# A change to a kernel

A Trainium2 kernel in raw Bass. Each change is traced through the code before it is run; then its result is given, and at the end why.

## The inputs

From the reference program:

~~~python
kernel_name = 'mk_gnn_preln_d4_gnn_r32_7fdc14'
~~~

The reference program's inputs, by name, type and shape:

~~~text
x: float32 [3125, 128]
src: int32 [53125]
dst: int32 [53125]
edge_type_8: int32 [53125]
edge_weight: float32 [53125]
L0_gnn_W1: float32 [128, 128]
L0_gnn_W2: float32 [128, 128]
L0_gnn_a_s: float32 [128]
L0_gnn_a_t: float32 [128]
L1_gnn_weight: float32 [4, 128, 128]
L1_gnn_w_comp: float32 [8, 4]
L1_gnn_root_weight: float32 [128, 128]
L1_gnn_bias: float32 [128]
L2_gnn_W1: float32 [128, 128]
L2_gnn_b1: float32 [128]
L2_gnn_g1: float32 [128]
L2_gnn_be1: float32 [128]
L2_gnn_W2: float32 [128, 128]
L2_gnn_b2: float32 [128]
L2_gnn_g2: float32 [128]
L2_gnn_be2: float32 [128]
L3_gnn_Wq1: float32 [128, 128]
L3_gnn_bq1: float32 [128]
L3_gnn_Wk1: float32 [128, 128]
L3_gnn_bk1: float32 [128]
L3_gnn_Wv1: float32 [128, 128]
L3_gnn_bv1: float32 [128]
L3_gnn_We1: float32 [1, 128]
L3_gnn_Ws1: float32 [128, 128]
L3_gnn_bs1: float32 [128]
L3_gnn_Wq2: float32 [128, 128]
L3_gnn_bq2: float32 [128]
L3_gnn_Wk2: float32 [128, 128]
L3_gnn_bk2: float32 [128]
L3_gnn_Wv2: float32 [128, 128]
L3_gnn_bv2: float32 [128]
L3_gnn_We2: float32 [1, 128]
L3_gnn_Ws2: float32 [128, 128]
L3_gnn_bs2: float32 [128]
~~~

## The kernel

This version passes the check below. Parts that the changes do not touch are left out, as marked.

~~~python
import concourse.bass as bass
from concourse import mybir
from contextlib import ExitStack
class Tally:
    def __init__(self, sem):
        self.sem, self.n, self.at = sem, 0, None
    def enter(self, i, per):
        self.at = (i, per, self.n)
    def leave(self, trips):
        _, per, start = self.at
        self.n, self.at = start + per * trips, None
    def leave_iteration(self):
        assert self.n - self.at[2] == self.at[1], (self.n - self.at[2], self.at[1])
    def step(self, instruction):
        instruction.then_inc(self.sem, 1)
        self.n += 1
        return self.value()
    def value(self):
        return self.n if self.at is None else self.at[0] * self.at[1] + self.n
def gnn_stack_kernel(nc, A, out):
    f32, bf16, i32, u32 = mybir.dt.float32, mybir.dt.bfloat16, mybir.dt.int32, mybir.dt.uint32
    ALU, ACT, AX = mybir.AluOpType, mybir.ActivationFunctionType, mybir.AxisListType
    ds = bass.ds
    N, D = A["x"].shape
    E = A["src"].shape[0]
    P = 128
    TPG, GPC = 4, 8
    TPC = TPG * GPC
    NCH = -(-E // (P * TPC))
    T = NCH * TPC
    EP = T * P
    NB = 2 * -(-(N + P) // (2 * P))
    NP = NB * P
    NPAIR = NB // 2
    NG = NCH * GPC
    SPAN = TPG * P
    R1, R2, R3 = (P * t + 1 for t in range(1, TPG))
    assert TPG == 4 and R1 * R2 * R3 < 1 << 24
    QS = 2
    FREE = GPC
    LRING = 9
    AHEAD = 4
    ONE = 8
    HEADS, HD = 4, D // 4
    NREL, NBASE = A["L1_gnn_w_comp"].shape
    BIG = 1e30
    EPS = 1e-5
    LASTROWS = N - (N // P) * P
    FULLB = N // P
    assert NP % NCH == 0 and NCH * TPC * P - E < P and TPC * HEADS == P
    ctx = ExitStack()
    with ctx:
        ctx.enter_context(nc.allow_non_contiguous_dma(reason="columns of a few vectors, and one value for each window"))
        def sb(name, shape, dt=f32):
            return ctx.enter_context(nc.sbuf_tensor(name, shape, dt))
        def sem(name):
            return ctx.enter_context(nc.semaphore(name))
        def dram(name, shape, dt=f32):
            return nc.dram_tensor(name, shape, dt).ap()
# ... lines 60 to 76 left out
        iota_j = sb("iota_window", [P, P])
        zeros_w = sb("zero_weights", [P, P], bf16)
        neg_iota_p = sb("minus_partition", [P, 1])
        ones_row = sb("ones_row", [1, P])
# ... lines 81 to 95 left out
        nbI = sb("shared_node", [1, NCH], i32)
        Sb = sb("edge_node_onehot", [P, GPC, TPG, P])
        prod = sb("query_key_products", [P, 2, TPG * D])
        msg = sb("messages", [P, 2, TPG, D])
        STa = sb("window_distance", [P, 2, TPG * P], bf16)
        ST = sb("node_edge_onehot", [P, 2, TPG * P])
# ... lines 102 to 113 left out
        SF = sb("tile_forward_max", [1, HEADS, TPC + 1])
# ... lines 115 to 152 left out
        ring4 = ring[:].rearrange("p (t w) -> p t w", w=2 * D)
        stage = Sb[:].rearrange("p g t j -> p (g t j)")
        stage2 = [stage[:, 0:1024], stage[:, 1024:2048]]
        hdT = vbuf[:, 0:NP]
        lrows = ring[:, 0:LRING * TPG * D].rearrange("p (t w) -> p t w", w=D)
        dinvT = ring[:, LRING * TPG * D:LRING * TPG * D + NP]
        W1nat, W2nat, g1nat, g2nat = (prod[:, 0, m * D:(m + 1) * D] for m in range(4))
        node_work = STa[:].rearrange("p k n -> p (k n)").bitcast(f32)
        stats, mv, exN2 = (node_work[:, NB * a:NB * (a + n)].rearrange("p (b n) -> p b n", n=n)
                           for a, n in ((0, 6), (6, 2), (8, 8)))
        extblk = msg[0:8, 0, 0:2, :]
        tmpA = msg[:, 1, 0:2, :]
        blk2 = prod[:, 0, 0:2 * P].rearrange("p (k n) -> p k n", n=P)
        basisW = prod[:, 1, :].rearrange("p (b d) -> p b d", d=D)
# ... lines 167 to 176 left out
        dst_rel = numT[0:TPC, NCH * P:2 * NCH * P].rearrange("q (c p) -> q c p", p=P)
        drow_out = msg[0:TPC].rearrange("p a t d -> p (a t d)").bitcast(bf16)[:, 0:NCH * P].rearrange("q (c p) -> q c p", p=P)
        wx = hT[:].rearrange("p (b d) -> p b d", d=D)
        QX = [ctx.enter_context(nc.psum_tensor(f"QX{i}", [P, TPG, 256], f32)) for i in range(2)]
        NU = [ctx.enter_context(nc.psum_tensor(f"NU{i}", [P, 512], f32)) for i in range(2)]
        MID = ctx.enter_context(nc.psum_tensor("MID", [P, 512], f32))
        MTB = ctx.enter_context(nc.psum_tensor("MTB", [P, 512], f32))
        EX = [MID, MTB]
        QXf = [q[:].rearrange("p t w -> p (t w)") for q in QX]
        names = """spans_ready consts_ready edges_zeroed edges_loaded dst_copied pads_stored dst_loaded x_zeroed x_loaded
            weights_in1  lanes_ready lanesT_ready  drow_stored pen_stored pen_loaded idx_ready
            wT_ready wT_used wmul_ready prep_done src_ready
            dve act_own pool_own
            k_used v_kept rows_used
            drow_in0 drow_in1 st_ready expand_done prod_done qwe_kept
            alpha_ready xT_ready scans_ready rows_ready rowscan_ready cols_ready M_ready MT_ready am_ready
            delta_ready fac_psum ident_ready wprep_done we_ready r0_ready tab_kept rescaled gsum_done lin_used p_ready fac_ready msg_ready s_ready nu_ready nu_used factors_ready
            zeroed stats_ready sqrt_done norm_ready h_row hT_psum hT_block tab_psum staged stored0 stored1
            gcn_pre_psum gcn_pre_used
# ... lines 196 to 198 left out
        S = {n: sem(n) for n in names}
        gathered = [sem(f"gathered{g}") for g in range(GPC)]
        lgathered = [sem(f"linear_gathered{g}") for g in range(LRING)]
        qwin_in = [sem(f"qwin_in{g}") for g in range(GPC)]
        NDL = 16 * (3 * HEADS + 3)
        STORES = [2, 1, 1, 1, 2, 2]
        NWEIGHTS = 6 + 2 * 10 + 4 + 6
        PER = {False: 8, True: 14}
        SBASE = [0, 4 * NG, 5 * NG, NG, 2 * NG, 3 * NG]
        STB = [16 + 16 * NPAIR * sum(STORES[:n + 1]) for n in range(6)]
        block = ctx.enter_context(nc.Block())
        ATT = [dict(k=0, H=1, table=att0_d, width=132, win=q0_d, ww=4, v0=0),
               dict(k=1, H=HEADS, table=kv_d, width=2 * D, win=q_d, ww=132, v0=D),
               dict(k=2, H=HEADS, table=kv_d, width=2 * D, win=q_d, ww=132, v0=D)]
        LIN = [dict(k=0, table=rel_d, idx=relI), dict(k=1, table=gcn_d, idx=srcI), dict(k=2, table=gcn_d, idx=srcI)]
        ORDER = ["att0", "lin0", "lin1", "lin2", "att1", "att2"]
# ... lines 215 to 217 left out
        def _(sp):
# ... lines 219 to 254 left out
            def store_tables(n, parts):
                with sp.Fori(0, NPAIR) as i:
                    for k in range(2):
                        sp.wait_ge(S["staged"], ONE + 2 * NPAIR * n + 2 * i + k + 1)
                        for m, (table, width, off) in enumerate(parts):
                            ins = sp.dma_start(table[ds((2 * i + k) * P, P), :], stage2[k][:, off:off + width])
                            ins.then_inc(S[f"stored{k}"], 16)
            def attention_inputs(a):
# ... lines 263 to 291 left out
        def _(pool):
# ... lines 293 to 303 left out
            pool.memset(pe8[:], 1.0)
            pool.memset(zeros_w[:], 0.0)
            for q in range(2):
                pool.memset(WeH8[q][:], 0.0)
# ... lines 308 to 328 left out
            def linear_gathers(n, p):
                pool.wait_ge(S["stored0"], STB[n])
                pool.wait_ge(S["stored1"], STB[n])
                for k in range(NG):
                    K = NG * p["k"] + k
                    if k >= LRING:
                        pool.wait_ge(S["rows_used"], K - LRING + 1)
                    for t in range(TPG):
                        pool.indirect_dma_start(
                            out=lrows[:, TPG * (K % LRING) + t, :], out_offset=None, in_=p["table"],
                            in_offset=bass.IndirectOffsetOnAxis(ap=p["idx"][:, TPG * k + t:TPG * k + t + 1].bitcast(u32), axis=0)
                        ).then_inc(lgathered[K % LRING], 16)
            pool.wait_ge(S["idx_ready"], 2)
            attention_gathers(0, ATT[0], ("v_kept",), (0,))
# ... lines 343 to 347 left out
        def _(act):
# ... lines 349 to 354 left out
            def load(dst, src):
                act.dma_start(dst, src).then_inc(S["weights_in1"], 16)
# ... lines 357 to 376 left out
            SC = HD ** -0.5
# ... lines 378 to 391 left out
            def deviations(m):
                act.wait_ge(S["stats_ready"], m + 1)
                act.activation(rstd[:], mv[:, :, 1], ACT.Sqrt, bias=eps_t[:]).then_inc(S["sqrt_done"], 1)
            def normed_blocks(i, k, m):
                act.wait_ge(S["hT_psum"], ONE + NB * m + 2 * i + k - 1)
                act.activation(hrow[:, k, :], xN[:, ds(2 * i + k, 1), :].rearrange("p a d -> p (a d)"), ACT.Relu,
                               bias=nbias[:, ds(2 * i + k, 1)], scale=rstd[:, ds(2 * i + k, 1)]).then_inc(S["h_row"], 1)
            def stage_table(i, k, n):
                act.wait_ge(S["tab_psum"], ONE + NB * n + 2 * i + k + 1)
                act.wait_ge(S[f"stored{k}"], (STB[n - 1] if n else 16) + i * (16 * STORES[n]))
                if n == 0:
                    act.copy(stage2[k][:, 0:132], QXf[k][:, 0:132]).then_inc(S["tab_kept"], 1)
                elif n == 1:
                    act.copy(stage2[k][:, 0:NREL * D], QXf[k][:, 0:NREL * D]).then_inc(S["staged"], 1)
                elif n in (2, 3):
                    act.activation(stage2[k][:, 0:D], QXf[k][:, 0:D], ACT.Copy,
                                   scale=dinvN[:, ds(2 * i + k, 1)]).then_inc(S["staged"], 1)
                else:
                    act.copy(stage2[k][:, 0:388], QXf[k][:, 0:388]).then_inc(S["staged"], 1)
            def norm_tables(m, n):
                deviations(m)
                act.wait_ge(S["norm_ready"], m + 1)
                for k in range(2):
                    normed_blocks(0, k, m)
                with act.Fori(0, NPAIR - 1) as i:
                    for k in range(2):
                        normed_blocks(i + 1, k, m)
                        stage_table(i, k, n)
                for k in range(2):
                    stage_table(NPAIR - 1, k, n)
            def attention(a):
# ... lines 423 to 429 left out
                def targets(c, g):
                    if g % (GPC // 2) == 0:
                        act.wait_ge(S[f"drow_in{g // (GPC // 2)}"], 16 * cb + 16 * (c + 1))
                    q = g % (GPC // 2) * TPG * P
                    act.wait_ge(S["expand_done"], ONE + b + GPC * c + g - 1)
                    own.step(act.activation(STa[:, g % 2, :], drow_sb[:, g // (GPC // 2), q:q + TPG * P], ACT.Square,
                                            bias=neg_iota_p[:]))
                    act.wait_ge(own.sem, own.value())
                    act.activation(ST[:, g % 2, :], STa[:, g % 2, :], ACT.Relu, bias=1.0, scale=-1.0
                                   ).then_inc(S["st_ready"], 1)
                def values(c, g):
                    act.wait_ge(gathered[g], gb + 16 * TPG * (c + 1))
                    if not isinstance(c, int):
                        act.wait_ge(S["msg_ready"], ONE + b + GPC * (c - 1) + g + 1)
                    act.copy(vals[:, TPG * g:TPG * g + TPG, :], rows[:, TPG * g:TPG * g + TPG, v0:v0 + vw]
                             ).then_inc(S["v_kept"], 1)
                def edge_terms(c, g):
                    act.wait_ge(S["k_used"], (a["k"] - 1) * (NG + FREE) + FREE + GPC * c + g + 1)
                    act.wait_ge(S["alpha_ready"], ONE + cb + c)
                    act.copy(qwe[:, :, TPG * g:TPG * (g + 1)].rearrange("p h t -> p t h"),
                             QX[g % 2][:, :, D:D + HEADS]).then_inc(S["qwe_kept"], 1)
                def front(c):
                    for g in range(GPC):
                        if g + 2 < GPC:
                            targets(c, g + 2)
                        values(c, g)
                        if L3 and g:
                            edge_terms(c, g - 1)
                    if L3:
                        edge_terms(c, GPC - 1)
                def exponentials(c):
                    act.wait_ge(S["am_ready"], ONE + cb + c + 1)
                    act.wait_ge(S["nu_ready"], ONE + b + GPC * c)
                    rws = H if L3 else 2
                    act.activation(pe8[:, 0:rws, :], am[:, 0:rws, :], ACT.Exp).then_inc(S["p_ready"], 1)
                    act.wait_ge(S["fac_psum"], cb + c + 1)
                    act.wait_ge(S["rescaled"], ONE + cb + c)
                    act.activation(facs[:, 0:1], MTB[:, P:P + 1], ACT.Exp)
                    ex = 8 if L3 else 3
                    act.activation(facs[0:ex, 1:2], MTB[0:ex, P + 1:P + 2], ACT.Exp).then_inc(S["fac_ready"], 1)
                for g in range(2):
                    targets(0, g)
# ... lines 472 to 481 left out
            def copy_blocks(i, k, f, src):
                b = ds((2 * i + k) * P, P)
                act.wait_ge(S["fin_psum"], ONE + NB * f + 2 * i + k - 1)
                if f in (1, 3, 4):
                    act.copy(blkT[:, k, :], hT[:, b])
                if f in (3, 4):
                    act.copy(extblk[:, k, :], extT[:, b])
                act.copy(numblk[:, k, :], src[:, b]).then_inc(S["blk_copied"], 1)
# ... lines 490 to 507 left out
            def graph_norm(j):
                act.wait_ge(S["numT_ready"], 3 + j)
                act.activation(vbuf[:, 0:N], numT[:, 0:N], ACT.Identity, accum_out=small[:, 0:1]).then_inc(S["gsum_ready"], 1)
                act.wait_ge(S["gsq_ready"], 2 * j + 1)
                act.activation(vbuf[:, 0:N], numT[:, 0:N], ACT.Square, bias=small[:, 2:3], accum_out=small[:, 3:4]
                               ).then_inc(S["gsum_ready"], 1)
                act.wait_ge(S["gsum_psum"], 2 * j + 2)
                act.activation(small[:, 4:5], MTB[:, 1:2], ACT.Sqrt, bias=eps_t[:], scale=1.0 / (N * D)).then_inc(S["sqrt_done"], 1)
                act.wait_ge(S["gsq_ready"], 2 * j + 2)
                act.activation(hT[:], numT[:], ACT.Relu, bias=small[:, 7:8], scale=small[:, 6:7]).then_inc(S["hT_all"], 1)
# ... lines 518 to 544 left out
        def _(dve):
# ... lines 546 to 548 left out
            def then(ins):
                dve.wait_ge(d.sem, d.step(ins))
            def tt(o, x, y, op):
                return dve.tensor_tensor(o, x, y, op)
# ... lines 553 to 592 left out
            then(dve.tensor_copy(srcI[:, 0:T], MID[:, 0:T]))
            dve.scalar_tensor_tensor(relI[:, 0:T], srcI[:, 0:T], float(NREL), MTB[:, 0:T], ALU.mult, ALU.add)
            dve.tensor_copy(ewP[:], QXf[0][:, 0:T])
            dve.tensor_copy(dstP[:], NU[0][:, 0:T])
            dve.tensor_copy(startP[:], NU[1][:, 0:T]).then_inc(S["idx_ready"], 2)
            dve.memset(numS[:], 0.0).then_inc(S["zeroed"], 1)
            for q in range(NBASE):
# ... lines 600 to 612 left out
            def norm_stats(m):
                for b in range(NB):
                    last = dve.bn_stats(stats[:, b, :], xN[:, b, :])
                then(last)
                for b in range(NB):
                    last = dve.bn_aggr(mv[:, b, :], stats[:, b, :])
                last.then_inc(S["stats_ready"], 1)
                dve.wait_ge(S["sqrt_done"], m + 1 + (2 if m == 3 else 0))
                then(dve.reciprocal(rstd[:], rstd[:]))
                dve.scalar_tensor_tensor(nbias[:], mv[:, :, 0], -1.0, rstd[:], ALU.mult, ALU.mult).then_inc(S["norm_ready"], 1)
            def transposed_block(i, k, m, n, to):
                dve.wait_ge(S["hT_psum"], ONE + NB * m + 2 * i + k + 1)
                if n:
                    dve.tensor_copy(hT[:, ds((2 * i + k) * P, P)], NU[k][:, 256:384])
                dve.wait_ge(S["tab_psum"], ONE + NB * n + 2 * i + k - 1)
                dve.tensor_copy(to[:, k, :], NU[k][:, 256:384]).then_inc(S["hT_block"], 1)
            def norm_tables(m, n):
                norm_stats(m)
                with dve.Fori(0, NPAIR) as i:
                    for k in range(2):
                        transposed_block(i, k, m, n, blkT)
                    if n == 0:
                        for k in range(2):
                            dve.wait_ge(S["tab_kept"], 2 * i + k + 1)
                            dve.tensor_copy(wx[:, ds(2 * i + k, 1), :].rearrange("p a d -> p (a d)"), QXf[k][:, 0:D])
                            tt(stage2[k][:, 132:133], stage2[k][:, 130:131], stage2[k][:, 131:132], ALU.max
                               ).then_inc(S["staged"], 1)
            def span_base(c, g):
                return dve.value_load(span_baseI[0:1, ds(c * GPC + g, 1)], min_val=0, max_val=N)
            def attention(a):
                b, cb, H = att_base(a), a["k"] * NCH, a["H"]
                L3 = a["k"] > 0
                LN = P
# ... lines 646 to 657 left out
                def products(c, g):
                    dve.wait_ge(S["expand_done"], ONE + b + GPC * c + g + 1)
                    dve.wait_ge(gathered[g], gb + 16 * TPG * (c + 1))
                    if g >= 2:
                        dve.wait_ge(d.sem, d.value())
                    tt(prod[:, g % 2, :].rearrange("p (t w) -> p t w", w=D), QX[g % 2][:, :, 0:D],
                       rows[:, TPG * g:TPG * g + TPG, 0:D], ALU.mult).then_inc(S["k_used"], 1)
                def head_sums(c, g):
                    dve.wait_ge(S["k_used"], kb + GPC * c + g + 1)
                    d.step(dve.tensor_reduce(
                        alphax[:, :, TPG * g:TPG * g + TPG].rearrange("p h t -> p t h"),
                        prod[:, g % 2, :].rearrange("p (t h d) -> p t h d", t=TPG, h=HEADS), AX.X, ALU.add))
                def at(x, c):
                    return x[:, c, :] if isinstance(c, int) else x[:, ds(c, 1), :].rearrange("p a d -> p (a d)")
                def softmax_factors(c, shared, ahead):
                    def onehots(g0, g1):
                        for g in range(g0, g1):
                            tt(Sb[:, g], iota_j[:].unsqueeze(1).broadcast_to([P, TPG, P]),
                               dstP[:, ds(c * TPC + TPG * g, TPG)].unsqueeze(2).broadcast_to([P, TPG, P]),
                               ALU.is_equal).then_inc(S["s_ready"], 1)
# ... lines 678 to 718 left out
                    dve.wait_ge(S["MT_ready"], cb + c + 1)
                    mt = MTB[:, 0:LN].rearrange("p (h t) -> p h t", h=HEADS)
                    last = tt(am[:, 0:H, :], alpha[:, 0:H, :], mt[:, 0:H, :], ALU.subtract)
                    if not L3:
# ... lines 723 to 725 left out
                    dl = delta[:, :, 0:H]
                    mnew = MTB[0:1, 0:LN].rearrange("p (h t) -> p h t", h=HEADS)[:, 0:H, 0].unsqueeze(1).broadcast_to([1, 2, H])
                    then(tt(dl, rin[:, 0:H, 0].unsqueeze(1).broadcast_to([1, 2, H]), mnew, ALU.subtract))
                    dve.tensor_scalar(delta_feat[:].rearrange("p (h d) -> p h d", h=H),
# ... lines 730 to 748 left out
                def add_sums(c, g, base):
                    dve.wait_ge(S["nu_ready"], ONE + b + GPC * c + g + 1)
                    dve.wait_ge(S["nu_used"], ONE + b + GPC * c + g)
                    w = ds(base, SPAN)
                    tt(numS[:, w], numS[:, w], NU[g % 2][:], ALU.add)
                    tt(extS[0:ex, w], extS[0:ex, w], EX[g % 2][0:ex, 0:SPAN], ALU.add).then_inc(S["nu_used"], 1)
                def messages(c, g):
                    dve.wait_ge(S["v_kept"], vb + GPC * c + g + 1)
                    dve.wait_ge(S["nu_ready"], ONE + b + GPC * c + max(g - 1, 0))
                    v = vals[:, TPG * g:TPG * g + TPG, 0:D].rearrange("p t (h d) -> p t h d", h=H)
                    f = pe8[:, 0:H, TPG * g:TPG * g + TPG].rearrange("p h t -> p t h").unsqueeze(3).broadcast_to([P, TPG, H, D // H])
                    tt(msg[:, g % 2].rearrange("p t (h d) -> p t h d", h=H), v, f, ALU.mult).then_inc(S["msg_ready"], 1)
                def chunk(c, ahead):
                    shared = dve.value_load(nbI[0:1, ds(c, 1)], min_val=0, max_val=N)
# ... lines 763 to 786 left out
                d.leave(NCH - 1)
                chunk(NCH - 1, False)
                dve.wait_ge(S["nu_used"], ONE + b + NG)
            def linear(p):
                for k in range(2):
                    dve.wait_ge(S[f"stored{k}"], STB[1 + p["k"]])
                def onehots(k):
                    K = NG * p["k"] + k
                    if k >= GPC:
                        dve.wait_ge(S["rows_used"], K - GPC + 1)
                    tt(Sb[:, k % GPC], iota_j[:].unsqueeze(1).broadcast_to([P, TPG, P]),
                       dstP[:, TPG * k:TPG * k + TPG].unsqueeze(2).broadcast_to([P, TPG, P]),
                       ALU.is_equal).then_inc(S["s_ready"], 1)
                for k in range(AHEAD):
                    onehots(k)
                for k in range(NG):
                    K = NG * p["k"] + k
# ... lines 804 to 810 left out
                    base = span_base(k // GPC, k % GPC)
                    dve.wait_ge(S["rows_used"], K + 1)
                    if k:
                        dve.wait_ge(S["lin_used"], K)
                    w = ds(base, SPAN)
                    tt(numS[:, w], numS[:, w], NU[k % 2][:], ALU.add).then_inc(S["lin_used"], 1)
                dve.wait_ge(S["lin_used"], NG * (p["k"] + 1))
            def extras():
                dve.wait_ge(S["ext_psum"], EXT[0] + 1)
                EXT[0] += 1
                then(dve.tensor_copy(exN[:].rearrange("p b e -> p (b e)"), MID[:, 0:8 * NB]))
            EXT = [0]
# ... lines 823 to 832 left out
            with dve.Fori(0, NPAIR) as i:
                d.enter(i, 2)
                for k in range(2):
                    b = ds(2 * i + k, 1)
                    dve.wait_ge(S["fin_psum"], ONE + 2 * i + k + 1)
                    dve.scalar_tensor_tensor(tmpA[:, k, :], wx[:, b, :].rearrange("p a d -> p (a d)"), exN2[:, b, 1], NU[k][:, 0:P],
                                             ALU.mult, ALU.add).then_inc(S["fin_used"], 1)
                    dve.wait_ge(S["fin_used"], ONE + 2 * i + k + 1)
                    xb = xN[:, b, :].rearrange("p a d -> p (a d)")
                    d.step(dve.scalar_tensor_tensor(xb, tmpA[:, k, :], exN2[:, b, 3], xb, ALU.mult, ALU.add))
                d.leave_iteration()
            d.leave(NPAIR)
            dve.wait_ge(d.sem, d.value())
            dve.wait_ge(S["deg_sqrt"], 1)
            then(dve.reciprocal(dinvN[:], dinvN[:]))
            dve.memset(numS[:], 0.0)
            dve.memset(done_mark[:], 0.0).then_inc(S["zeroed"], 1)
            norm_tables(1, 1)
            linear(LIN[0])
            dve.memset(done_mark[:], 0.0).then_inc(S["numT_ready"], 1)
            with dve.Fori(0, NPAIR) as i:
                for k in range(2):
                    xb = xN[:, ds(2 * i + k, 1), :].rearrange("p a d -> p (a d)")
                    dve.wait_ge(S["fin_psum"], ONE + NB + 2 * i + k + 1)
                    dve.scalar_tensor_tensor(xb, NU[k][:, 0:P], 0.0, xb, ALU.max, ALU.add).then_inc(S["fin_used"], 1)
            dve.wait_ge(S["fin_used"], ONE + 2 * NB)
            then(dve.memset(numS[:], 0.0))
            norm_tables(2, 2)
            def graph_layer(j):
                for q in range(13):
                    dve.wait_ge(S["gcn_pre_psum"], 13 * j + q + 1)
                    w = slice(256 * q, 256 * q + 256)
                    tt(hdT[:, w], QXf[q % 2][:, 0:256], dinvT[:, w], ALU.mult).then_inc(S["gcn_pre_used"], 1)
                linear(LIN[1 + j])
                then(tt(numT[:], numT[:], hdT, ALU.add))
                tt(numT[:], numT[:], dinvT, ALU.mult).then_inc(S["numT_ready"], 1)
                dve.wait_ge(S["gsum_ready"], 2 * j + 1)
                bc, gc, bec = (gcol[:, 3 * j + m:3 * j + m + 1] for m in range(3))
                dve.scalar_tensor_tensor(small[:, 1:2], bc, float(N), small[:, 0:1], ALU.mult, ALU.add
                                         ).then_inc(S["gsum_done"], 1)
                dve.wait_ge(S["gsum_psum"], 2 * j + 1)
                dve.scalar_tensor_tensor(small[:, 2:3], MTB[:, 0:1], -1.0 / (N * D), bc, ALU.mult, ALU.add).then_inc(S["gsq_ready"], 1)
                dve.wait_ge(S["sqrt_done"], 3 + j + 1)
                then(dve.reciprocal(small[:, 5:6], small[:, 4:5]))
                then(tt(small[:, 6:7], small[:, 5:6], gc, ALU.mult))
                dve.scalar_tensor_tensor(small[:, 7:8], small[:, 2:3], small[:, 6:7], bec, ALU.mult, ALU.add
                                         ).then_inc(S["gsq_ready"], 1)
                dve.wait_ge(S["hT_all"], j + 1)
                then(dve.memset(numS[:], 0.0))
            graph_layer(0)
            graph_layer(1)
            with dve.Fori(0, NPAIR) as i:
                for k in range(2):
                    xb = xN[:, ds(2 * i + k, 1), :].rearrange("p a d -> p (a d)")
                    dve.wait_ge(S["fin_psum"], ONE + 2 * NB + 2 * i + k + 1)
                    tt(xb, NU[k][:, 0:P], xb, ALU.add).then_inc(S["fin_used"], 1)
            dve.wait_ge(S["fin_used"], ONE + 3 * NB)
            then(dve.memset(extS[:], 0.0))
            norm_tables(3, 4)
            for j in range(2):
                attention(ATT[1 + j])
                dve.memset(done_mark[:], 0.0).then_inc(S["numT_ready"], 1)
                extras()
                then(dve.tensor_scalar(exN2[:, :, 0:4], exN[:, :, 0:4], 1e-30, None, ALU.max))
                then(dve.reciprocal(exN2[:, :, 4:8], exN2[:, :, 0:4]))
                with dve.Fori(0, NPAIR) as i:
                    d.enter(i, 2 + 2 * j)
                    for k in range(2):
                        b = ds(2 * i + k, 1)
                        dve.wait_ge(S["fin_psum"], ONE + (3 + j) * NB + 2 * i + k + 1)
                        rden = exN2[:, b, 4:8].rearrange("p a h -> p (a h)").unsqueeze(2).broadcast_to([P, HEADS, HD])
                        then(tt(tmpA[:, k, :].rearrange("p (h d) -> p h d", h=HEADS),
                                NU[k][:, 0:P].rearrange("p (h d) -> p h d", h=HEADS), rden, ALU.mult))
                        if j == 0:
                            dve.wait_ge(S["hT_psum"], ONE + 4 * NB + 2 * i + k - 1)
                            tt(hrow[:, k, :], tmpA[:, k, :], NU[k][:, P:2 * P], ALU.add).then_inc(S["h_row"], 1)
                        else:
                            then(tt(tmpA[:, k, :], tmpA[:, k, :], NU[k][:, P:2 * P], ALU.add))
                            xb = xN[:, b, :].rearrange("p a d -> p (a d)")
                            tt(xb, tmpA[:, k, :], xb, ALU.add).then_inc(S["xo_ready"], 1)
                    d.leave_iteration()
                    for k in range(2 if j == 0 else 0):
                        transposed_block(i, k, 4, 5, blk2)
                d.leave(NPAIR)
                if j == 0:
                    dve.wait_ge(S["fin_psum"], ONE + 4 * NB)
                    dve.memset(numS[:], 0.0)
                    then(dve.memset(extS[:], 0.0))
        @block.tensor
        def _(pe):
            I = ident
            for name in ("expand_done", "nu_ready", "hT_psum", "tab_psum", "fin_psum"):
                pe.sem_inc(S[name], ONE)
            def mm(o, l, r, start=True, stop=True):
                return pe.matmul(o, l, r, start=start, stop=stop)
            pe.wait_ge(S["ident_ready"], 1)
            pe.wait_ge(S["src_ready"], 2)
            for x, to in ((src_in, MID[:]), (type_in, MTB[:]), (ew_in, QXf[0])):
                for c in range(NCH):
                    last = pe.transpose(to[:, TPC * c:TPC * (c + 1)], x[:, c, :], I[0:TPC, 0:TPC])
                last.then_inc(S["lanesT_ready"], 1)
            pe.wait_ge(S["weights_in1"], 16 * NWEIGHTS)
            pe.transpose(QXf[1][:, 0:D], W1nat, I[:])
            pe.transpose(QXf[1][:, D:2 * D], g1nat, I[:])
            pe.transpose(QXf[1][:, 2 * D:3 * D], g2nat, I[:])
            mm(QXf[1][:, 3 * D:3 * D + 1], W1nat, acol[:, 0:1])
            mm(QXf[1][:, 3 * D + 1:3 * D + 2], W2nat, acol[:, 1:2])
            for q in range(2):
                last = pe.transpose(QXf[1][:, 512 + D * q:512 + D * (q + 1)], Rq[q][:, 2 * D:3 * D], I[:])
            last.then_inc(S["wT_ready"], 1)
            pe.wait_ge(S["lanes_ready"], 1)
            for x, to in ((dst_rel, NU[0][:]), (dst3[0][0:TPC], NU[1][:])):
                for c in range(NCH):
                    last = pe.transpose(to[:, TPC * c:TPC * (c + 1)], x[:, c, :], I[0:TPC, 0:TPC])
                last.then_inc(S["lanesT_ready"], 1)
            pe.wait_ge(S["wT_used"], 1)
            pe.wait_ge(S["we_ready"], 2)
            for q in range(2):
                mm(QXf[0][:, 512 + 4 * q:516 + 4 * q], wqT[:, q, :], WeH8[q][:, 4:8])
                mm(QXf[0][0:1, 520 + 4 * q:524 + 4 * q], wecol[:, 2 + q:3 + q], WeH8[q][:, 4:8])
                last = pe.transpose(QXf[0][0:8, 640 + 128 * q:768 + 128 * q], WeH8[q][:], I[:])
            last.then_inc(S["wmul_ready"], 1)
            pe.wait_ge(S["wprep_done"], 1)
            pe.wait_ge(S["idx_ready"], 2)
            pe.wait_ge(S["r0_ready"], 2)
            def transpose_row(i, k, m, n):
                pe.wait_ge(S["h_row"], ONE + NB * m + 2 * i + k + 1)
                pe.wait_ge(S["hT_block"], ONE + NB * n + 2 * i + k - 1)
                pe.transpose(NU[k][:, 256:384], hrow[:, k, :], I[:]).then_inc(S["hT_psum"], 1)
            def table_block(i, k, n, block):
                pe.wait_ge(S["hT_block"], ONE + NB * n + 2 * i + k + 1)
                pe.wait_ge(S["staged"], ONE + NB * n + 2 * i + k - 1)
                h = block[:, k, :]
                if n == 0:
                    last = mm(QXf[k][:, 0:132], h, R0[:])
                elif n == 1:
                    w = Wr[:].rearrange("p r d -> p (r d)")
                    mm(QXf[k][:, 0:512], h, w[:, 0:512])
                    last = mm(QXf[k][:, 512:1024], h, w[:, 512:1024])
                elif n in (2, 3):
                    last = mm(QXf[k][:, 0:D], h, (G1T, G2T)[n - 2][:])
                else:
                    mm(QXf[k][:, 0:388], h, Rq[n - 4][:], stop=False)
                    last = mm(QXf[k][:, 0:388], ones_row[:], bq[n - 4][:], start=False)
                last.then_inc(S["tab_psum"], 1)
            def norm_tables(m, n):
                for k in range(2):
                    transpose_row(0, k, m, n)
                with pe.Fori(0, NPAIR - 1) as i:
                    for k in range(2):
                        table_block(i, k, n, blkT)
                        transpose_row(i + 1, k, m, n)
                for k in range(2):
                    table_block(NPAIR - 1, k, n, blkT)
            pe.wait_ge(S["spans_ready"], 1)
            def offsets(c, g):
                v = pe.value_load(tile_offI[0:1, ds(c * GPC + g, 1)], min_val=0, max_val=R1 * R2 * R3 - 1)
                v2 = v // R1
                return [0, v % R1, v2 % R2, v2 // R2]
            def clear(bank, rows):
                mm(bank[0:rows, 0:SPAN], zeros_w[:, 0:rows],
                   fpen[:, 0:TPG, :].rearrange("q c p -> q (c p)"), True, False)
            def attention(a):
                b, cb, H = att_base(a), a["k"] * NCH, a["H"]
                L3 = a["k"] > 0
                LN = P
                ex = 8 if L3 else 3
                kb = (a["k"] - 1) * (NG + FREE) + FREE
                sb0 = SBASE[a["k"]]
                def expand(c, g):
                    pe.wait_ge(S["st_ready"], ONE + b + GPC * c + g + 1)
                    pe.wait_ge(qwin_in[g], 16 * TPG * cb + 16 * TPG * (c + 1))
                    if L3:
                        pe.wait_ge(S["k_used"], kb + GPC * c + max(g - 1, 0))
                        pe.wait_ge(S["qwe_kept"], ONE + (a["k"] - 1) * NG + GPC * c + max(g - 1, 0))
                    elif g == 0:
                        pe.wait_ge(S["am_ready"], ONE + cb + c)
                    for t in range(TPG):
                        to = QX[g % 2][:, t, 0:132] if L3 else QXf[0][:, 4 * (TPG * g + t):4 * (TPG * g + t) + 4]
                        last = mm(to, ST[:, g % 2, t * P:(t + 1) * P], qwin[:, g % QS, t, 0:a["ww"]])
                    last.then_inc(S["expand_done"], 1)
                def softmax_moves(c, ahead):
                    pe.wait_ge(S["alpha_ready"], ONE + cb + c + 1)
                    x = (alpha if L3 else alphax)[:].rearrange("p h t -> p (h t)")
                    pe.transpose(MID[:, 0:P], x, I[:]).then_inc(S["xT_ready"], 1)
                    pe.wait_ge(S["scans_ready"], cb + c + 1)
                    mm(MID[0:1, P:2 * P], Fs[:, P - 1:P], I[:])
                    mm(MID[0:1, 2 * P:3 * P], Bs[:, 0:1], I[:]).then_inc(S["rows_ready"], 1)
                    pe.wait_ge(S["rowscan_ready"], cb + c + 1)
                    mm(MID[:, 384:385], before_row[:], ones_row[:, 0:1])
                    mm(MID[:, 385:386], after_row[:], ones_row[:, 0:1]).then_inc(S["cols_ready"], 1)
                    pe.wait_ge(S["M_ready"], cb + c + 1)
                    pe.transpose(MTB[:, 0:P], Ms[:], I[:]).then_inc(S["MT_ready"], 1)
                    if ahead and L3:
                        expand(c + 1, 0)
                    pe.wait_ge(S["delta_ready"], cb + c + 1)
                    mm(MTB[:, P:P + 1], delta_feat[:], ones_row[:, 0:1])
                    mm(MTB[0:ex, P + 1:P + 2], (delta_ext3 if L3 else delta_ext0)[:, 0:ex], ones_row[:, 0:1]
                       ).then_inc(S["fac_psum"], 1)
                    pe.wait_ge(S["factors_ready"], cb + c + 1)
                def window_sums(c, g):
                    off = offsets(c, g)
                    pe.wait_ge(S["s_ready"], sb0 + GPC * c + g + 1)
                    pe.wait_ge(S["nu_used"], ONE + b + GPC * c + max(g - 1, 0))
                    clear(EX[g % 2], 8)
                    for t in range(TPG):
                        mm(EX[g % 2][0:ex, ds(off[t], P)], pe8[:, 0:ex, TPG * g + t], Sb[:, g, t, :], False, t == TPG - 1)
                    clear(NU[g % 2], P)
                    pe.wait_ge(S["msg_ready"], ONE + b + GPC * c + g + 1)
                    for t in range(TPG):
                        last = mm(NU[g % 2][:, ds(off[t], P)], msg[:, g % 2, t, :], Sb[:, g, t, :], False, t == TPG - 1)
                    last.then_inc(S["nu_ready"], 1)
                for g in range(GPC):
                    expand(0, g)
                with pe.Fori(0, NCH - 1) as c:
                    softmax_moves(c, True)
                    if not L3:
                        expand(c + 1, 0)
                    for g in range(GPC):
                        if g + 1 < GPC:
                            expand(c + 1, g + 1)
                        window_sums(c, g)
                softmax_moves(NCH - 1, False)
                for g in range(GPC):
                    window_sums(NCH - 1, g)
            def linear(p):
                for k in range(NG):
                    K = NG * p["k"] + k
                    off = offsets(k // GPC, k % GPC)
                    if K >= 2:
                        pe.wait_ge(S["lin_used"], K - 1)
                    clear(NU[k % 2], P)
                    pe.wait_ge(S["s_ready"], SBASE[3 + p["k"]] + k + 1)
                    pe.wait_ge(lgathered[K % LRING], 16 * TPG * (K // LRING + 1))
                    for t in range(TPG):
                        last = mm(NU[k % 2][:, ds(off[t], P)], lrows[:, TPG * (K % LRING) + t, :], Sb[:, k % GPC, t, :],
                                  False, t == TPG - 1)
                    last.then_inc(S["rows_used"], 1)
            def transposes_of_extras(j):
                pe.wait_ge(S["numT_ready"], (1, 5, 6)[j])
                for b in range(NB):
                    last = pe.transpose(MID[:, 8 * b:8 * b + 8], extT[:, b * P:(b + 1) * P], I[0:8, 0:8])
                last.then_inc(S["ext_psum"], 1)
            def finish_block(i, k, f):
                pe.wait_ge(S["blk_copied"], NB * f + 2 * i + k + 1)
                pe.wait_ge(S["fin_used"] if f < 3 else (S["h_row"] if f == 3 else S["xo_ready"]),
                           ONE + (NB * f if f < 3 else (4 * NB if f == 3 else 0)) + 2 * i + k - 1)
                if f == 3:
                    pe.wait_ge(S["hT_block"], ONE + 5 * NB + 2 * i + k - 1)
                o = NU[k][:, 0:P]
                if f in (0, 2):
                    last = pe.transpose(o, numblk[:, k, :], I[:])
                elif f == 1:
                    mm(o, numblk[:, k, :], I[:], stop=False)
                    mm(o, blkT[:, k, :], rootW[:], start=False, stop=False)
                    last = mm(o, ones_row[:], brow[:, 0, :], start=False)
                else:
                    mm(o, numblk[:, k, :], I[:], stop=False)
                    mm(o, extblk[:, k, :], WeH8T[f - 3][:], start=False)
                    o2 = NU[k][:, P:2 * P]
                    mm(o2, blkT[:, k, :], Wsk[f - 3][:], stop=False)
                    last = mm(o2, ones_row[:], brow[:, 1 + f - 3, :], start=False)
                last.then_inc(S["fin_psum"], 1)
            def self_loops(j):
                for q in range(13):
                    if q > 1:
                        pe.wait_ge(S["gcn_pre_used"], 13 * j + q - 1)
                    if q == 0:
                        pe.wait_ge(S["staged"], ONE + NB * (3 + j))
                    mm(QXf[q % 2][:, 0:256], (G1T, G2T)[j][:], hT[:, 256 * q:256 * q + 256]).then_inc(S["gcn_pre_psum"], 1)
            def graph_sums(j):
                pe.wait_ge(S["gsum_done"], j + 1)
                mm(MTB[:, 0:1], ones_f[:], small[:, 1:2]).then_inc(S["gsum_psum"], 1)
                pe.wait_ge(S["gsum_ready"], 2 * j + 2)
                mm(MTB[:, 1:2], ones_f[:], small[:, 3:4]).then_inc(S["gsum_psum"], 1)
            norm_tables(0, 0)
            attention(ATT[0])
            transposes_of_extras(0)
            with pe.Fori(0, NPAIR) as i:
                for k in range(2):
                    finish_block(i, k, 0)
            norm_tables(1, 1)
            pe.wait_ge(S["staged"], ONE + NB * 2)
            for q in range(13):
                pe.wait_ge(S["deg_sqrt"], max(q, 1))
                mm(QXf[q % 2][:, 0:256], sel_deg[:], extT[:, 256 * q:256 * q + 256]).then_inc(S["deg_psum"], 1)
            linear(LIN[0])
            with pe.Fori(0, NPAIR) as i:
                for k in range(2):
                    finish_block(i, k, 1)
            norm_tables(2, 2)
            self_loops(0)
            linear(LIN[1])
            graph_sums(0)
            with pe.Fori(0, NPAIR) as i:
                for k in range(2):
                    table_block(i, k, 3, blkT)
            self_loops(1)
            linear(LIN[2])
            graph_sums(1)
            with pe.Fori(0, NPAIR) as i:
                for k in range(2):
                    finish_block(i, k, 2)
            norm_tables(3, 4)
            attention(ATT[1])
            transposes_of_extras(1)
            with pe.Fori(0, NPAIR) as i:
                for k in range(2):
                    finish_block(i, k, 3)
                for k in range(2):
                    transpose_row(i, k, 4, 5)
                for k in range(2):
                    table_block(i, k, 5, blk2)
            attention(ATT[2])
            transposes_of_extras(2)
            with pe.Fori(0, NPAIR) as i:
                for k in range(2):
                    finish_block(i, k, 4)
def kernel(**inputs):
    import numpy as _np
    import concourse.bacc as _bacc
    from concourse import mybir as _mybir
    from concourse.bass_utils import run_bass_kernel_spmd as _run
    nc = _bacc.Bacc("TRN2", target_bir_lowering=False, num_devices=1)
    arrays, args = {}, {}
    for name, value in inputs.items():
        a = _np.ascontiguousarray(value)
        arrays[f"in_{name}_dram"] = a
        args[name] = nc.dram_tensor(f"in_{name}_dram", a.shape, _mybir.dt.from_np(a.dtype), kind="ExternalInput").ap()
    out = nc.dram_tensor("out_0_dram", inputs["x"].shape, _mybir.dt.float32, kind="ExternalOutput").ap()
    gnn_stack_kernel(nc, args, out)
    r = _run(nc, [arrays], core_ids=[0])
    return r.results[0]["out_0_dram"]
~~~

## The check

Each version is built for the chip and then run in the instruction-level simulator with its race detector on. The run must end, and the outputs must be finite and agree with the reference within bounds. A version can fail by a data race, a semaphore race, a deadlock, NaN or inf, wrong values, a read of memory that it has not written, or a refusal by the build. The simulator fills memory that was never written with NaN and refuses most reads of bytes that still belong to an earlier tile.

## Change 1, to the kernel above

~~~diff
--- before.py
+++ after.py
@@ -1040,8 +1040,8 @@
                     clear(NU[g % 2], P)
                     pe.wait_ge(S["msg_ready"], ONE + b + GPC * c + g + 1)
                     for t in range(TPG):
-                        last = mm(NU[g % 2][:, ds(off[t], P)], msg[:, g % 2, t, :], Sb[:, g, t, :], False, t == TPG - 1)
-                    last.then_inc(S["nu_ready"], 1)
+                        mm(NU[g % 2][:, ds(off[t], P)], msg[:, g % 2, t, :], Sb[:, g, t, :], False, False)
+                    mm(NU[g % 2][:, 0:1], zeros_w[:], zeros_w[:, 0:1], False).then_inc(S["nu_ready"], 1)
                 for g in range(GPC):
                     expand(0, g)
                 with pe.Fori(0, NCH - 1) as c:
@@ -1065,9 +1065,9 @@
                     pe.wait_ge(S["s_ready"], SBASE[3 + p["k"]] + k + 1)
                     pe.wait_ge(lgathered[K % LRING], 16 * TPG * (K // LRING + 1))
                     for t in range(TPG):
-                        last = mm(NU[k % 2][:, ds(off[t], P)], lrows[:, TPG * (K % LRING) + t, :], Sb[:, k % GPC, t, :],
-                                  False, t == TPG - 1)
-                    last.then_inc(S["rows_used"], 1)
+                        mm(NU[k % 2][:, ds(off[t], P)], lrows[:, TPG * (K % LRING) + t, :], Sb[:, k % GPC, t, :],
+                           False, False)
+                    mm(NU[k % 2][:, 0:1], zeros_w[:], zeros_w[:, 0:1], False).then_inc(S["rows_used"], 1)
             def transposes_of_extras(j):
                 pe.wait_ge(S["numT_ready"], (1, 5, 6)[j])
                 for b in range(NB):
~~~

### Trace

1. The hunks. Hunk 1, `window_sums`: the four message matmuls into `NU[g % 2]` all get stop False, and a fifth matmul `mm(NU[g % 2][:, 0:1], zeros_w[:], zeros_w[:, 0:1], False)` takes over `then_inc(S["nu_ready"], 1)`. Hunk 2, `linear`: the same with `NU[k % 2]` and `S["rows_used"]`. `Sb`, `msg`, `lrows` and `pe8` keep their accesses, and no wait is added or removed.

2. Arguments of the new call. `def mm(o, l, r, start=True, stop=True)` maps the fourth positional False to start, and stop stays True. A wrong reading, False as stop with start True, would clear the bank's bits. The signature excludes it.

3. Shapes and dtypes. `zeros_w = sb("zero_weights", [P, P], bf16)` gives a stationary operand of 128 x 128 and a moving operand of 128 x 1, both bf16 in SBUF at partition 0. The output is `[128, 1]` fp32 in PSUM, one word in one bank. lhsT.T @ rhs is [128, 1], which matches. One-column outputs already exist: `mm(MTB[:, P:P + 1], delta_feat[:], ones_row[:, 0:1])`. The operands are legal.

4. Are all of `zeros_w`'s bytes written before the new read? `pool.memset(zeros_w[:], 0.0)` fills the whole tensor. In each group `clear(NU[...], P)` reads `zeros_w[:, 0:128]`, the very same bytes, earlier on the same queue. The Pool-to-PE wait sits in the left-out parts or is carried by another semaphore, but whatever orders the clear's read orders the later one on PE too. Nobody printed writes `zeros_w` again.

5. Values, group c=0, g=0. `clear(NU[0], P)` has start True over columns 0:512: bits cleared, then set, with data zero. Matmul t=0 adds at offset 0, columns 0..127; t=1..3 add at off[1..3]. The new one has start False at column 0, whose bit is set by the clear, so it adds 0*0 summed over 128 rows, which is 0. Column 0 keeps its sum. For g=7 the bank is NU[1], with the same sequence. In `linear`, k=0 uses NU[0], k=1 NU[1], and k=NG-1 = 8*NCH-1 is odd, so NU[1]; each begins with its own `clear`. No number changes.

6. Does moving stop matter? The old stop True sat on t=3, which covers only columns off[3]..off[3]+127 of 512. DVE nevertheless reads the whole `NU[g % 2][:]`, so a stop that had to cover every read element was never there. The new stop is in the same bank and is the last write of the group. The Trainium skill's PSUM page says `last_mm` behaves as 0x0 on the chip. Whether stop is tracked per bank or not at all, the group is ended before the read.

7. Mixed dtypes in one group: fp32 messages followed by a bf16 zero product. The group already opened with a product whose stationary operand is the bf16 `zeros_w`, and accumulation is in fp32 PSUM words, so the tail is the same kind of product as the head.

8. Does `nu_ready` still mean that all four windows and the EX sums have landed? It is attached to a real matmul, not to a nop. The tensor-engine page of the Trainium skill states that MATMULs start and complete in program order, and only LDWEIGHTS is pulled ahead. So completion of the fifth implies the four before it, plus the EX matmuls. `messages` waits `ONE + b + GPC*c + max(g-1, 0)`: for g=2 that is one group done, hence msg slot 0 has been read. The pulled-ahead weight load reads only constant zeros.

9. Is the new write inside the bank's ownership? DVE's read of group g starts after `nu_ready` reaches ...+g+1, which the new matmul itself raises. The next write into that bank is group g+2's clear, after `nu_used` ≥ ONE+b+GPC*c+g+1. In `linear` K=2 waits `lin_used` ≥ 1, and DVE waits `rows_used` ≥ K+1. No write overlaps a read.

10. Counts. Each group still raises its semaphore once: NG per attention, NG per linear. Waits such as `rows_used` ≥ K-LRING+1 (K=9 needs 1) and K-GPC+1 (k=8 in the first pass needs 1) are met at the same points. The removed `last` assignments have no other reader in either function.

11. Forecast. The riskiest access is the extra write to column 0 of a live accumulator; start False after the bank-wide `clear` and the zero operands close it, and in-order matmul completion closes the moved increment. Left-out lines of `attention` and `linear` on DVE see identical semaphore totals. The version should pass.

Verdict before the run: it passes the check (chance of passing: 96 in 100).

### Result

The version passed the check. It also gave the right result on a Trainium2 chip.

## Why change 1 passed

A near version failed with a data race:

~~~text
PsumBankConflict: PSUM bank conflict (core 0): Activation READ(QX0) and the earlier PE WRITE(QX0) both use PSUM bank 1, partitions 0-31, and nothing orders them: the earlier instruction is PE instruction #4158 and engine Activation is only synchronized with PE instructions through #4147.
Prior Instruction I-34401 :  PE Matmult out=[dt.float32@QX0_set+1023:[[1024, 128], [1, 1]]] in=[dt.bfloat16@zero_weights_set:[[128, 128], [1, 1]], dt.bfloat16@zero_weights_set:[[128, 128], [1, 128]]] start_tensor_calc=True stop_tensor_calc=True tile_size=(128, 128) tile_position=(0, 0)  update:S[nu_ready]++1
[cut]
~~~

From that version to this one:

~~~diff
--- before.py
+++ after.py
@@ -1041,6 +1041,6 @@
                     pe.wait_ge(S["msg_ready"], ONE + b + GPC * c + g + 1)
                     for t in range(TPG):
-                        mm(NU[g % 2][:, ds(off[t], P)], msg[:, g % 2, t, :], Sb[:, g, t, :], False, t == TPG - 1)
-                    mm(QXf[0][:, 1023:1024], zeros_w[:], zeros_w[:, 0:1]).then_inc(S["nu_ready"], 1)
+                        mm(NU[g % 2][:, ds(off[t], P)], msg[:, g % 2, t, :], Sb[:, g, t, :], False, False)
+                    mm(NU[g % 2][:, 0:1], zeros_w[:], zeros_w[:, 0:1], False).then_inc(S["nu_ready"], 1)
                 for g in range(GPC):
                     expand(0, g)
@@ -1067,6 +1067,6 @@
                     for t in range(TPG):
                         mm(NU[k % 2][:, ds(off[t], P)], lrows[:, TPG * (K % LRING) + t, :], Sb[:, k % GPC, t, :],
-                           False, t == TPG - 1)
-                    mm(MTB[:, 511:512], zeros_w[:], zeros_w[:, 0:1]).then_inc(S["rows_used"], 1)
+                           False, False)
+                    mm(NU[k % 2][:, 0:1], zeros_w[:], zeros_w[:, 0:1], False).then_inc(S["rows_used"], 1)
             def transposes_of_extras(j):
                 pe.wait_ge(S["numT_ready"], (1, 5, 6)[j])
~~~

The change moves the increments of `nu_ready` and `rows_used` onto an added matmul. The easiest place to break is the bank that this matmul writes.

It writes `NU[g % 2][:, 0:1]` (in `linear`, `NU[k % 2]`), the bank that the four preceding matmuls just filled. PE may already write there: the group waited on `nu_used` or, in `linear` from K=2 on, `lin_used`. DVE adds that bank only after the `nu_ready` or `rows_used` that the added matmul raises.

Start is False, so it adds a zero product to a column whose bit `clear` has set. By the tensor-engine page of the Trainium skill, matmuls complete in program order, so its increment also covers the four real ones.

The near version wrote `QXf[0][:, 1023:1024]`. The message puts that write in PSUM bank 1 of QX0, against an Activation read that nothing orders. The reader is likely `edge_terms`, whose `act.copy` takes `QX[g % 2][:, :, D:D + HEADS]`. It waits on `k_used` and `alpha_ready`, while `window_sums(c, g)` runs beside `expand(c + 1, g + 1)`. No wait in `window_sums` concerns QX. Its used column 1023 is not among those read, but the PSUM page's rule is by bank and quadrant, not by address. Keeping the write in NU avoids the conflict.

The trace in hindsight. The forecast was right. Step 9 decided it: the added write stays in the NU bank, between the waits that let PE write it and the increment that lets DVE read it. Step 5 settled the values and step 8 the moved increment. Step 4 left the Pool-to-PE ordering of `zeros_w` to left-out lines and argued from the earlier read by `clear`. Step 6 left open how stop is tracked; the pass and the chip's right result settle that this placement is accepted and the sums stay correct.

To carry over. When a matmul is added only to carry a semaphore increment, check that its output bank is one that PE owns at that moment. A column nobody reads, in a bank that another engine reads, is not enough.
